# A change to a kernel

A Trainium2 kernel in raw Bass. Each change is traced through the code before it is run; then its result is given, and at the end why.

## The inputs

From the reference program:

~~~python
kernel_name = 'mk_decoder_preln_d2_seqx_r4_218c71'
~~~

The reference program's inputs, by name, type and shape:

~~~text
x: float32 [16, 256, 256]
ctx_1024: float32 [16, 256, 256]
fside_Bx1xSxS2_0: float32 [16, 1, 256, 256]
L0_attn_Wq: float32 [16, 256, 64]
L0_attn_Wk: float32 [16, 256, 64]
L0_attn_Wv: float32 [16, 256, 64]
L0_attn_Wo: float32 [16, 64, 256]
L0_attn_bq: float32 [16, 64]
L0_attn_bk: float32 [16, 64]
L0_attn_bv: float32 [16, 64]
L0_attn_bo: float32 [256]
L0_xattn_Wq: float32 [1024, 256]
L0_xattn_Wk: float32 [1024, 256]
L0_xattn_Wv: float32 [1024, 256]
L0_xattn_Wo: float32 [256, 1024]
L0_ffn_norm_weight: float32 [256]
L0_ffn_gate_w: float32 [8, 256]
L0_ffn_w1: float32 [8, 512, 256]
L0_ffn_b1: float32 [8, 512]
L0_ffn_w2: float32 [8, 256, 512]
L0_ffn_b2: float32 [8, 256]
L1_attn_w_qkv: float32 [768, 256]
L1_attn_w_out: float32 [256, 256]
L1_xattn_Wq: float32 [256, 256]
L1_xattn_bq: float32 [256]
L1_xattn_Wk: float32 [256, 256]
L1_xattn_bk: float32 [256]
L1_xattn_Wv: float32 [256, 256]
L1_xattn_bv: float32 [256]
L1_ffn_w_q: float32 [256, 512]
L1_ffn_w_k: float32 [256, 512]
L1_ffn_w_gate: float32 [256, 64]
L1_ffn_value_experts: float32 [8, 8, 256, 64]
L1_ffn_output_experts: float32 [8, 8, 64, 256]
~~~

## The kernel

This version passes the check below. Parts that the changes do not touch are left out, as marked.

~~~python
from contextlib import ExitStack
import concourse.bass as bass
from concourse import mybir
ALU = mybir.AluOpType
ACT = mybir.ActivationFunctionType
F32 = mybir.dt.float32
F32R = mybir.dt.float32r
U32 = mybir.dt.uint32
X = mybir.AxisListType.X
P = 128
D = 256
DC = D // P
S = 256
ST = S // P
B = 16
TILES = B * ST
# ... lines 17 to 25 left out
def run_steps(eng, steps, stages, last_lag, ahead=0):
# ... lines 27 to 32 left out
    with eng.Fori(lead, B - 1) as b:
# ... lines 34 to 39 left out
    at = back % steps
# ... lines 41 to 48 left out
class Pieces:
    STAGES = 2
    WINDOW = 4
    def __init__(self, nc, ctx, tag, stage, list, groups=None):
        self.stage, self.list, self.groups = stage, list, groups
# ... lines 54 to 56 left out
        self.split = ctx.enter_context(nc.semaphore(f"{tag}_split"))
    def whole(self, n):
        _, _, place, src = self.list[n]
# ... lines 60 to 65 left out
    def load(self, eng, first, last):
        for n in range(first, min(last, len(self.list))):
            if n >= self.WINDOW and not self.groups:
                eng.wait_ge(self.split, n - self.WINDOW + 1)
            eng.dma_start(self.whole(n), self.list[n][3]).then_inc(self.arrival(n)[0], 16)
    def all_split(self, eng):
        eng.wait_ge(self.split, len(self.list))
    def load_rest(self, eng):
        self.load(eng, self.STAGES, len(self.list))
        self.all_split(eng)
    def round(self, nc, act, first, last):
        for n in range(first, min(last, len(self.list))):
            act.wait_ge(*self.arrival(n))
            nc.scalar.copy(self.list[n][0], self.whole(n)).then_inc(self.rounded, 1)
    def rest_by_pool(self, nc, pool, first, last):
        for n in range(first, min(last, len(self.list))):
            pool.wait_ge(self.rounded, n + 1)
            nc.gpsimd.tensor_tensor(self.list[n][1], self.whole(n), self.list[n][0].bitcast(F32),
                                    ALU.subtract).then_inc(self.split, 1)
    def rest(self, nc, dve, first, last):
        for n in range(first, min(last, len(self.list))):
            dve.wait_ge(self.rounded, n + 1)
            nc.vector.tensor_tensor(self.list[n][1], self.whole(n), self.list[n][0].bitcast(F32),
                                    ALU.subtract).then_inc(self.split, 1)
# ... lines 90 to 97 left out
def constants(nc, c, pieces, load_first):
    with nc.semaphore("s_zero") as filled, nc.semaphore("s_const") as const_ready, \
            nc.semaphore("s_stats") as stats, nc.sbuf_tensor("bn_first", [P, MEASURED, 6], F32) as bn_all, \
# ... lines 101 to 139 left out
        def _(dve):
# ... lines 141 to 149 left out
            for half, heads in ((c.half16, c.head16), (c.half16k, c.head16k)):
                nc.vector.tensor_reduce(half[:], heads[:].rearrange("p (r t) -> p t r", t=2), X, ALU.add)
# ... lines 152 to 168 left out
def attention(nc, c, tag, pieces, w, load_next, cross=False, causal=False, bias=None, bo=None):
# ... lines 170 to 174 left out
    with ExitStack() as ctx:
        sb = lambda name, shape, dt=F32: ctx.enter_context(nc.sbuf_tensor(f"{tag}_{name}", shape, dt))
# ... lines 177 to 238 left out
        def steps(eng, slot):
            run_steps(eng, PAIRS, slot, LAST)
# ... lines 241 to 260 left out
        def _(pe):
# ... lines 262 to 271 left out
            def project(g, s, b):
# ... lines 273 to 276 left out
                if not late(b, 1):
                    pe.wait_ge(pieces.split, s + 1)
# ... lines 279 to 292 left out
                if not late(b, 1):
                    pe.wait_ge(pieces.split, s + 2 - s % 2)
# ... lines 295 to 361 left out
        def _(dve):
# ... lines 363 to 394 left out
            def take_q(g, s):
# ... lines 396 to 404 left out
                else:
                    last = nc.vector.tensor_scalar(qT[:, s % 2, :], ps_q[:, 0:S], bias["q"][:, s:s + 1], 64 ** -0.5,
                                                   ALU.add, ALU.mult)
# ... lines 408 to 412 left out
            def row_max(g, s, j):
# ... lines 414 to 417 left out
                for i in range(ST):
                    n = (i + 1) * P if causal else S
                    add = c.causal[:, (ST - 1 - i) * P:(ST - 1 - i) * P + n] if causal else mask[:, i, :]
                    last = nc.vector.tensor_tensor_reduce(sm[:, j, i, 0:n], ps_s[j][:, i * S:i * S + n], add, -1.0,
                                                          3.0e38, ALU.add, ALU.min, nmx[:, j, i:i + 1])
# ... lines 423 to 435 left out
            def rest_z(g, s):
# ... lines 437 to 439 left out
                if bias is not None:
                    nc.vector.scalar_tensor_tensor(zT[1][:, s % 2, :], z, bias["v"][:, s:s + 1], high,
                                                   ALU.add, ALU.subtract).then_inc(zT_ready, 1)
                else:
                    nc.vector.tensor_tensor(zT[1][:, s % 2, :], z, high, ALU.subtract).then_inc(zT_ready, 1)
            def rest_inputs(b):
# ... lines 446 to 448 left out
                if isinstance(b, int) and b == 0 and not cross:
                    pieces.rest(nc, dve, 1, AHEAD)
                if cross:
# ... lines 452 to 454 left out
                    if isinstance(b, int) and b == 0:
                        pieces.rest(nc, dve, 1, AHEAD)
            def add_to_x(b):
                dve.wait_ge(projected, PAIRS * b + PAIRS)
                xb = c.x[:, bass.ds(b * ST, ST), :].rearrange("p a d -> p (a d)")
                nc.vector.tensor_tensor(xb, xb, ps_out[:], ALU.add).then_inc(out_read, 1)
            def add_bias(b):
                dve.wait_ge(out_read, b + 1)
                for i in range(ST):
                    xt = c.x[:, bass.ds(b * ST + i, 1), :].rearrange("p a d -> p (a d)")
                    last = nc.vector.tensor_tensor(xt, xt, bo[:], ALU.add)
# ... lines 466 to 472 left out
            def slot(b, s):
                if at := lagged(b, s, 5, PAIRS):
                    rest_z(at[0], at[1])
                if at := lagged(b, s, 0, PAIRS):
                    if not late(b, 1) and s:
                        pieces.rest(nc, dve, s + AHEAD - (s == 1), s + AHEAD + 1)
# ... lines 479 to 505 left out
            pieces.rest(nc, dve, 0, 1)
# ... lines 507 to 514 left out
        def _(act):
# ... lines 516 to 577 left out
            def slot(b, s):
                if at := lagged(b, s, 5, PAIRS):
                    take_z(at[0], at[1])
                if at := lagged(b, s, 0, PAIRS):
                    if not late(b, 1) and s:
                        pieces.round(nc, act, s + AHEAD - (s == 1), s + AHEAD + 1)
# ... lines 584 to 596 left out
            pieces.round(nc, act, 0, AHEAD)
# ... lines 598 to 600 left out
            steps(act, slot)
def routed_experts(nc, c, tag, pieces, w1, w2, gate_w, b1, b2, norm_w, load_next):
    E, HID, FC, TOPS = 8, 512, 4, 2
    NT = -(-(TOPS * TILES + E - 1) // 4) * 4
    WORDS, PER = NT // 4, 4
    Q = TOPS * TILES
    RT, RR, RY = 4, 4, 3
    GROUP = 8
    with ExitStack() as ctx:
        sb = lambda name, shape, dt=F32, room=ctx: room.enter_context(nc.sbuf_tensor(f"{tag}_{name}", shape, dt))
        ps = lambda name: ctx.enter_context(nc.psum_tensor(f"{tag}_{name}", [P, 512], F32))
        sem = lambda name: c.kept.enter_context(nc.semaphore(f"{tag}_{name}"))
        rstd = sb("rstd", [P, TILES])
        ms = sb("ms", [P, TILES])
        grow = sb("grow", [P, TILES])
        move = sb("move", [P, TILES])
        rms_eps = sb("rms_eps", [P, 1])
        wt, slot_at = c.wt, c.slot_at
        owner = sb("owner", [P, WORDS], U32)
        ids = sb("ids", [P, NT], U32)
        choosing = ExitStack()
        gating = ExitStack()
# ... lines 623 to 630 stand in the diff
        token_no = sb("token_no", [P, TILES], F32, choosing)
        tile_of = sb("tile_of", [P, Q], F32, choosing)
        row_of = sb("row_of", [P, Q], F32, choosing)
        logits = sb("logits", [P, TILES, E], F32, choosing)
        eq = sb("eq", [P, TILES, E], F32, choosing)
        one = sb("one", [P, TOPS, TILES, E], F32R, choosing)
        top = sb("top", [P, TOPS, TILES], F32, choosing)
        pick = sb("pick", [P, TILES], F32, choosing)
        diff = sb("diff", [P, TILES], F32, choosing)
        ex = sb("ex", [P, TILES], F32, choosing)
        ones_f = eq[:, 0:P // E, :].rearrange("p n e -> p (n e)")
        tri_f = eq[:, P // E:2 * P // E, :].rearrange("p n e -> p (n e)")
        ones = sb("ones", [P, P], F32R, choosing)
        tri = sb("tri", [P, P], F32R, choosing)
        run = [sb(f"run{n}", [P, Q // 2 + Q, E], F32, choosing) for n in range(2)]
        step128 = sb("step128", [P, TILES], F32, choosing)
        full = logits[:].rearrange("p n e -> p (n e)").rearrange("p (e k) -> p e k", e=E)
# ... lines 648 to 655 stand in the diff
        choosing.close()
        working = ExitStack()
        rows = sb("rows", [P, RR, D], F32, working)
        xT = [sb(f"xT{n}", [P, 2, DC, P], F32R, working) for n in range(2)]
        raw = sb("raw", [P, 2, HID], F32, working)
        h = sb("h", [P, 2, FC, P], F32, working)
        hT = [sb(f"hT{n}", [P, 2, FC, P], F32R, working) for n in range(2)]
        y = sb("y", [P, RY, D], F32, working)
        working.close()
        ps_x = [ps("ps_x0"), ps("ps_x1")]
        ps_h = [ps("ps_h0"), ps("ps_h1")]
        ps_t = [ps("ps_t0"), ps("ps_t1")]
        ps_y = [ps("ps_y0"), ps("ps_y1")]
        ps_l, ps_pre, ps_tot = ps_y[0], ps_t[0], ps_t[1]
        ps_ids = ps_y[1][:, 0:NT]
        root = sem("root")
        zeroed = sem("zeroed")
        t_out = [sem(f"t_out{n}") for n in range(2)]
        tile_hot = sem("tile_hot")
        hot_ready = sem("hot_ready")
        placed = sem("placed")
        t_ready = sem("t_ready")
        tT_ps = sem("tT_ps")
        tT_round = sem("tT_round")
        tT_ready = sem("tT_ready")
        gated = sem("gated")
        lT_ready = sem("lT_ready")
        l_ps = sem("l_ps")
        made = sem("made")
        made_pool = sem("made_pool")
        const_round = sem("const_round")
        ex_ready = sem("ex_ready")
        counted = sem("counted")
        rows_in = [sem(f"rows_in{n}") for n in range(RR)]
        xT_ps = sem("xT_ps")
        x_round = sem("x_round")
        x_ready = sem("x_ready")
        h_ps = sem("h_ps")
        raw_ready = sem("raw_ready")
        ht_ps = sem("ht_ps")
        gelu_done = sem("gelu_done")
        h_round = sem("h_round")
        hT_ready = sem("hT_ready")
        y_ps = sem("y_ps")
# ... lines 700 to 706 stand in the diff
        def all_stored(eng):
# ... lines 708 to 714 stand in the diff
            return regs, lambda n: ((words[n // PER] >> (4 * (n % PER))) & 7).with_bounds(min_val=0, max_val=E - 1)
        block = ctx.enter_context(nc.Block())
        @block.sync
        def _(sp):
            def store_t(b):
                sp.wait_ge(t_ready, b + 1)
                sp.dma_start(c.slots[ST * b:ST * b + ST].rearrange("n p d -> p n d"),
                             t[:, (ST * b) % RT:(ST * b) % RT + ST, :]).then_inc(t_out[b % 2], 16)
            pieces.load(sp, Pieces.STAGES, 4)
            for b in range(B):
                store_t(b)
                pieces.load(sp, 4 + b, 5 + b)
            pieces.all_split(sp)
            load_next(sp)
            def store_y(n):
                sp.wait_ge(y_ready, n + 1)
                sp.dma_start(c.y[n], y[:, n % RY, :]).then_inc(y_out[n % RY], 16)
            for n in range(NT):
                store_y(n)
            all_stored(sp)
        @block.gpsimd
        def _(pool):
            nc.gpsimd.memset(rms_eps[:], 1e-6).then_inc(root, 1)
            nc.gpsimd.memset(run[0][:, 0:Q // 2, :], 0.0).then_inc(zeroed, 1)
            nc.gpsimd.iota(rev[:], pattern=[[-1, E]], base=E, channel_multiplier=0,
                           allow_small_or_imprecise_dtypes=True).then_inc(made_pool, 1)
            nc.gpsimd.iota(row_no[:], pattern=[[1, P]], base=0, channel_multiplier=0,
                           allow_small_or_imprecise_dtypes=True).then_inc(made_pool, 1)
            nc.gpsimd.iota(block_no[:], pattern=[[1, NT]], base=0, channel_multiplier=0,
                           allow_small_or_imprecise_dtypes=True).then_inc(made_pool, 1)
            nc.gpsimd.iota(token_no[:], pattern=[[P, TILES]], base=0, channel_multiplier=1,
                           allow_small_or_imprecise_dtypes=True).then_inc(made_pool, 1)
            nc.gpsimd.iota(step128[:], pattern=[[P, TILES]], base=0, channel_multiplier=0,
                           allow_small_or_imprecise_dtypes=True).then_inc(made_pool, 1)
            for k in range(PER):
                nc.gpsimd.memset(power[:, :, k:k + 1], float(16 ** k)).then_inc(made_pool, 1)
            nc.gpsimd.memset(run[1][:, 0:Q // 2, :], 0.0).then_inc(made_pool, 1)
            for n in range(2):
                nc.gpsimd.memset(ends[n][:, 0:4], 0.0).then_inc(made_pool, 1)
            nc.gpsimd.memset(ones_f, 1.0).then_inc(made_pool, 1)
            pool.wait_ge(made_pool, 13)
            nc.gpsimd.affine_select(out=tri_f, in_=ones_f, compare_op=ALU.is_gt, fill=0.0, base=0,
# ... lines 757 to 765 stand in the diff
                pool.indirect_dma_start(rows[:, n % RR, :], None, c.slots.rearrange("n p d -> (n p) d"),
                                        bass.IndirectOffsetOnAxis(ap=ids[:, n:n + 1], axis=0)).then_inc(rows_in[n % RR], 16)
            for k in range(2):
                pool.wait_ge(t_out[k], 16 * B // 2)
            pool.wait_ge(made, PLACED)
            for n in range(RR):
                fetch_rows(n)
            for n in range(NT):
                if n + RR < NT:
                    fetch_rows(n + RR)
                pool.wait_ge(gelu_done, n + 1)
                if n >= 2:
                    pool.wait_ge(y_ps, n - 1)
                nc.gpsimd.tensor_copy(hT[0][:, n % 2], h[:, n % 2]).then_inc(h_round, 1)
        @block.tensor
        def _(pe):
            c.wait_weights(pe, tag)
            def turn_t(b):
                pe.wait_ge(t_ready, b + 1)
                if b >= 2:
                    pe.wait_ge(tT_ready, b - 1)
# ... lines 787 to 791 left out
            def gates(b):
                pe.wait_ge(tT_ready, b + 1)
                if b == 0:
                    pe.wait_ge(pieces.split, 1)
# ... lines 796 to 799 left out
                                    [a[:, b % 2, dc, :] for a in tT], dc == 0, dc == DC - 1)
                last.then_inc(gated, 1)
            def turn_gates(b):
                pe.wait_ge(lT_ready, b + 1)
                for i in range(ST):
                    n = ST * b + i
                    last = nc.tensor.transpose(ps_l[:, n * E:(n + 1) * E], lT[:, b % 2, i * P:(i + 1) * P], c.ident[0:E, 0:E])
                last.then_inc(l_ps, 1)
            for b in range(B + 2):
                if b < B:
                    turn_t(b)
                if 1 <= b <= B:
                    gates(b - 1)
                if b >= 2:
                    turn_gates(b - 2)
            pe.wait_ge(const_round, 2)
            pe.wait_ge(made, 13)
            nc.tensor.matmul(ps_tot[:], ones[:], one[:].rearrange("p r n e -> p (r n e)"), start=True, stop=True).then_inc(counted, 1)
            nc.tensor.matmul(ps_pre[:], tri[:], one[:].rearrange("p r n e -> p (r n e)"), start=True, stop=True).then_inc(counted, 1)
            for g in range(Q // GROUP):
                pe.wait_ge(hot_ready, g + 1)
                for i in range(GROUP):
# ... lines 822 to 829 stand in the diff
                    pe.wait_ge(x_ready, n - 1)
# ... lines 831 to 836 stand in the diff
                    pe.wait_ge(raw_ready, n - 1)
                e = owner_of(n)
                for dc in range(DC):
                    last = product3(nc, ps_h[n % 2][:], [a[:, n % 2, dc, :] for a in xT],
                                    [a[:, bass.ds(e, 1), dc, :].rearrange("p a h -> p (a h)") for a in w1], dc == 0, dc == DC - 1)
                last.then_inc(h_ps, 1)
            def turn_h(n):
                pe.wait_ge(raw_ready, n + 1)
                if n >= 2:
                    pe.wait_ge(gelu_done, n - 1)
                for f in range(FC):
                    last = nc.tensor.transpose(ps_t[n % 2][:, f * P:(f + 1) * P], raw[:, n % 2, f * P:(f + 1) * P], c.ident[:])
                last.then_inc(ht_ps, 1)
            def second(n):
                pe.wait_ge(hT_ready, n + 1)
                if n >= 2:
                    pe.wait_ge(y_ready, n - 1)
                e = owner_of(n)
                for f in range(FC):
# ... lines 856 to 862 stand in the diff
                if n < NT:
                    first(n)
                if 1 <= n <= NT:
                    turn_h(n - 1)
                if n >= 2:
                    second(n - 2)
            for r in regs:
                pe.free_register(r)
        @block.vector
        def _(dve):
            dve.wait_ge(root, 2)
            nc.vector.reciprocal(rstd[:], rstd[:]).then_inc(root, 1)
            dve.wait_ge(root, 3)
            nc.vector.tensor_tensor(ms[:], rstd[:], rstd[:], ALU.mult).then_inc(root, 1)
            dve.wait_ge(root, 4)
            nc.vector.tensor_tensor(ms[:], ms[:], c.mv[:, :, 1:2].rearrange("p a d -> p (a d)"), ALU.mult).then_inc(root, 1)
            dve.wait_ge(root, 6)
            nc.vector.reciprocal(ms[:], ms[:]).then_inc(root, 1)
            dve.wait_ge(root, 7)
            nc.vector.tensor_tensor(ms[:], ms[:], rstd[:], ALU.mult).then_inc(root, 1)
            dve.wait_ge(root, 8)
            def normal(n):
                return nc.vector.tensor_scalar(t[:, n % RT, :], xt(n), mean(n), ms[:, n:n + 1], ALU.subtract, ALU.mult)
            def normalise(b):
                if b >= 2:
                    dve.wait_ge(tT_ps, b - 1)
                    dve.wait_ge(t_out[b % 2], 16 * (b // 2))
                for i in range(ST):
                    last = normal(ST * b + i)
                last.then_inc(t_ready, 1)
            def rest_tT(b):
                dve.wait_ge(tT_round, b + 1)
                for dc in range(DC):
                    last = nc.vector.scalar_tensor_tensor(tT[1][:, b % 2, dc, :], ps_x[b % 2][:, dc * S:(dc + 1) * S], norm_w[:, dc:dc + 1],
                                                          tT[0][:, b % 2, dc, :].bitcast(F32), ALU.mult, ALU.subtract)
                last.then_inc(tT_ready, 1)
            normalise(0)
            c.wait_weights(dve, tag)
            normalise(1)
# ... lines 902 to 909 stand in the diff
                k += 1
                ins.then_inc(made, 1)
                dve.wait_ge(made, k)
            wide = lambda ap: ap.unsqueeze(2).broadcast_to([P, TILES, E])
            dve.wait_ge(l_ps, B)
            dve.wait_ge(made_pool, 14)
            dve.wait_ge(zeroed, 1)
            done(nc.vector.tensor_copy(flat(logits[:]), ps_l[:, 0:TILES * E]))
            def best(r):
                done(nc.vector.tensor_reduce(top[:, r, :], logits[:], X, ALU.max))
                done(nc.vector.tensor_tensor(eq[:], logits[:], wide(top[:, r, :]), ALU.is_equal))
                done(nc.vector.tensor_tensor(eq[:], eq[:], rev[:].unsqueeze(1).broadcast_to([P, TILES, E]), ALU.mult))
                done(nc.vector.tensor_reduce(pick[:], eq[:], X, ALU.max))
                done(nc.vector.tensor_tensor(one[:, r], eq[:], wide(pick[:]), ALU.is_equal))
            dve.wait_ge(const_round, 2)
            best(0)
            done(nc.vector.scalar_tensor_tensor(logits[:], one[:, 0].bitcast(F32), NEG_MIN, logits[:], ALU.mult, ALU.add))
            best(1)
            done(nc.vector.tensor_tensor(diff[:], top[:, 1, :], top[:, 0, :], ALU.subtract))
            dve.wait_ge(counted, 2)
            span = lambda n, shift: flat(run[n][:, Q // 2 - shift:Q // 2 - shift + Q, :])
            done(nc.vector.tensor_copy(span(0, 0), ps_tot[:]))
            shift, src = 1, 0
            while shift < Q:
                done(nc.vector.tensor_tensor(span(1 - src, 0), span(src, 0), span(src, shift), ALU.add))
                shift, src = 2 * shift, 1 - src
            total = run[src][:, Q // 2 + Q - 1:Q // 2 + Q, :].rearrange("p a e -> p (a e)")
            done(nc.vector.tensor_tensor(full, total.unsqueeze(2).broadcast_to([P, E, TILES]),
                                         step128[:].unsqueeze(1).broadcast_to([P, E, TILES]), ALU.is_gt))
            done(nc.vector.tensor_reduce(ends[0][:, 4:4 + E], full, X, ALU.add))
            done(nc.vector.tensor_scalar(first_row[:], ends[0][:, 4:4 + E], -1.0, None, ALU.mult))
            shift, side = 1, 0
            while shift < E:
                done(nc.vector.tensor_tensor(ends[1 - side][:, 4:4 + E], ends[side][:, 4:4 + E],
                                             ends[side][:, 4 - shift:4 - shift + E], ALU.add))
                shift, side = 2 * shift, 1 - side
            end = ends[side][:, 4:4 + E]
            done(nc.vector.tensor_tensor(first_row[:], first_row[:], end, ALU.add))
            done(nc.vector.tensor_scalar(first_row[:], first_row[:], float(P), None, ALU.mult))
            at = run[1 - src][:, Q // 2:Q // 2 + Q, :]
            done(nc.vector.tensor_tensor(flat(at), span(src, 0), ps_tot[:], ALU.subtract))
            done(nc.vector.tensor_tensor(flat(at), flat(at), ps_pre[:], ALU.add))
            done(nc.vector.tensor_tensor(at, at, first_row[:].unsqueeze(1).broadcast_to([P, Q, E]), ALU.add))
            done(nc.vector.tensor_tensor(at, at, one[:].rearrange("p r n e -> p (r n) e").bitcast(F32), ALU.mult))
            done(nc.vector.tensor_reduce(slot_f[:], at, X, ALU.add))
            done(nc.vector.tensor_scalar(tile_of[:], slot_f[:], 1.0 / P, -(P - 1) / (2.0 * P), ALU.mult, ALU.add))
            done(nc.vector.tensor_scalar(tile_of[:], tile_of[:], 1.5 * 2 ** 23, None, ALU.add))
            done(nc.vector.tensor_scalar(tile_of[:], tile_of[:], -1.5 * 2 ** 23, None, ALU.add))
            done(nc.vector.scalar_tensor_tensor(row_of[:], tile_of[:], -float(P), slot_f[:], ALU.mult, ALU.add))
            assert k == SLOTS, k
            for n in range(2):
                dve.wait_ge(t_out[n], 16 * B // 2)
            for g in range(Q // GROUP):
                if g >= 2:
                    dve.wait_ge(placed, g - 1)
                each = lambda ap, n: ap.unsqueeze(2).broadcast_to([P, GROUP, n])
# ... lines 966 to 986 stand in the diff
            done(nc.vector.reciprocal(wt[:, 0, :], wt[:, 0, :]))
            done(nc.vector.tensor_tensor(wt[:, 1, :], wt[:, 0, :], ex[:], ALU.mult))
# ... lines 989 to 995 stand in the diff
                    last = nc.vector.scalar_tensor_tensor(xT[1][:, n % 2, dc, :], ps_x[n % 2][:, dc * P:(dc + 1) * P], norm_w[:, dc:dc + 1],
                                                          xT[0][:, n % 2, dc, :].bitcast(F32), ALU.mult, ALU.subtract)
                last.then_inc(x_ready, 1)
            def take_raw(n):
                dve.wait_ge(h_ps, n + 1)
                if n >= 2:
                    dve.wait_ge(ht_ps, n - 1)
                nc.vector.tensor_copy(raw[:, n % 2, :], ps_h[n % 2][:]).then_inc(raw_ready, 1)
            def rest_h(n):
                dve.wait_ge(h_round, n + 1)
                nc.vector.tensor_tensor(hT[1][:, n % 2], h[:, n % 2], hT[0][:, n % 2].bitcast(F32), ALU.subtract).then_inc(hT_ready, 1)
            def take_y(n):
                dve.wait_ge(y_ps, n + 1)
                if n >= RY:
                    dve.wait_ge(y_out[n % RY], 16 * (n // RY))
# ... lines 1011 to 1016 stand in the diff
                if 2 <= n < NT + 2:
                    rest_h(n - 2)
                if n + 1 < NT:
                    rest_x(n + 1)
                if n < NT:
                    take_raw(n)
                if n < TILES:
                    nc.vector.tensor_scalar(xt(n), xt(n), grow[:, n:n + 1], move[:, n:n + 1], ALU.mult, ALU.subtract)
            for r in regs:
                dve.free_register(r)
        @block.scalar
        def _(act):
            nc.scalar.activation(rstd[:], c.mv[:, :, 1:2].rearrange("p a d -> p (a d)"), ACT.Sqrt, bias=c.eps[:]).then_inc(root, 1)
            act.wait_ge(root, 5)
            nc.scalar.activation(ms[:], ms[:], ACT.Sqrt, bias=rms_eps[:]).then_inc(root, 1)
            c.wait_weights(act, tag)
            pieces.round(nc, act, 0, 1)
            def take_lT(b):
                act.wait_ge(gated, b + 1)
                if b >= 2:
                    act.wait_ge(l_ps, b - 1)
                nc.scalar.copy(lT[:, b % 2, :], ps_h[b % 2][0:E, 0:S]).then_inc(lT_ready, 1)
            for b in range(B):
                act.wait_ge(tT_ps, b + 1)
                if b >= 2:
                    act.wait_ge(gated, b - 1)
                for dc in range(DC):
                    last = nc.scalar.mul(tT[0][:, b % 2, dc, :], ps_x[b % 2][:, dc * S:(dc + 1) * S], norm_w[:, dc:dc + 1])
# ... lines 1045 to 1060 stand in the diff
                    act.wait_ge(h_ps, n - 1)
                for dc in range(DC):
                    last = nc.scalar.mul(xT[0][:, n % 2, dc, :], ps_x[n % 2][:, dc * P:(dc + 1) * P], norm_w[:, dc:dc + 1])
                last.then_inc(x_round, 1)
            def gelu(n):
                act.wait_ge(ht_ps, n + 1)
                if n >= 2:
                    act.wait_ge(hT_ready, n - 1)
                at = owner_of(n) * FC
                for f in range(FC):
                    last = nc.scalar.activation(h[:, n % 2, f, :], ps_t[n % 2][:, f * P:(f + 1) * P], ACT.Gelu,
# ... lines 1072 to 1077 stand in the diff
                if n >= 1:
                    gelu(n - 1)
            for r in regs:
                act.free_register(r)
def small_heads(nc, c, tag, w_qk, w_v, load_next, softmax, bq=None, bk=None, bv=None, w_out=None):
    TOPS = 2
    STEPS, J, HD, W = 4, 4, 16, 32
    V_LAG = 3 if softmax else 2
    B_LAG = V_LAG + 1
    LAST = B_LAG if softmax else B_LAG + 2
    SW = ST * S if softmax else 3 * P
    def step_heads(wide, s):
        return wide[:, (s // 2) * P:(s // 2 + 1) * P].rearrange("p (j t e) -> p j t e", j=J, t=2)[:, :, s % 2, :]
    with ExitStack() as ctx:
        sb = lambda name, shape: ctx.enter_context(nc.sbuf_tensor(f"{tag}_{name}", shape, F32))
        ps = lambda name: ctx.enter_context(nc.psum_tensor(f"{tag}_{name}", [P, 512], F32))
        def sem(name):
            s = ctx.enter_context(nc.semaphore(f"{tag}_{name}"))
            if not softmax:
                c.spent_l1.append(s)
            return s
        rstd = sb("rstd", [P, TILES])
# ... lines 1100 to 1103 left out
        split = sb("split", [P, 2, S])
# ... lines 1105 to 1192 left out
        if not softmax:
            @block.gpsimd
            def _(pool):
# ... lines 1196 to 1210 left out
                def add_experts(b):
                    for i in range(ST):
# ... lines 1213 to 1219 left out
                        nc.gpsimd.tensor_tensor(xt, xt, fetched[:, i, 0, :], ALU.add).then_inc(half_sum, 1)
                        pool.wait_ge(weighted, TOPS * (n - ST) + 2)
                        pool.wait_ge(half_sum, n + 1)
                        nc.gpsimd.tensor_tensor(xt, xt, fetched[:, i, 1, :], ALU.add).then_inc(summed, 1)
# ... lines 1224 to 1228 left out
        else:
            @block.gpsimd
            def _(pool):
# ... lines 1232 to 1239 left out
                def apart(g, s, b):
# ... lines 1241 to 1244 left out
                    nc.gpsimd.tensor_scalar(split[:, s % 2, :], qk[:, s // 2, 0, :], c.half16[:, s % 2:s % 2 + 1], None,
                                            ALU.mult).then_inc(split_ready, 1)
                def fill_v(g, s, b):
# ... lines 1248 to 1251 left out
                    for i in range(ST):
                        last = nc.gpsimd.tensor_tensor(vp[:, s, i, :, 0:HD], step_heads(v_all[:, i, :], s), step_heads(bv[:], s), ALU.add)
# ... lines 1254 to 1267 left out
        def _(pe):
# ... lines 1269 to 1299 left out
            def scores(g, s):
# ... lines 1301 to 1307 left out
                for i in range(ST):
                    for j in range(J):
                        rows = slice(32 * j, 32 * j + 32)
                        still = split[rows, s % 2, i * P:(i + 1) * P]
# ... lines 1312 to 1394 left out
        def _(dve):
# ... lines 1396 to 1404 left out
            def add_first():
                for i in range(ST):
                    xt = c.x[:, i, :]
                    dve.wait_ge(gathered[i], 16 * TOPS)
                    nc.vector.scalar_tensor_tensor(xt, fetched[:, i, 0, :], c.wt[:, 0, i:i + 1], xt, ALU.mult,
                                                   ALU.add).then_inc(half_sum, 1)
                    dve.wait_ge(half_sum, i + 1)
                    nc.vector.scalar_tensor_tensor(xt, fetched[:, i, 1, :], c.wt[:, 1, i:i + 1], xt, ALU.mult,
                                                   ALU.add).then_inc(summed, 1)
# ... lines 1414 to 1431 left out
            def features(g, s, b):
# ... lines 1433 to 1436 left out
                nc.vector.scalar_tensor_tensor(qk[:, s // 2].rearrange("p w s -> p (w s)"), ps_p[:], 0.0, low[:],
                                               ALU.max, ALU.add).then_inc(qk_ready, 1)
# ... lines 1439 to 1445 left out
            def row_max(g, s, j):
# ... lines 1447 to 1449 left out
                nc.vector.tensor_reduce(nmx[:, j, :], ps_s[j][:].rearrange("p (i s) -> p i s", i=ST), X, ALU.max,
# ... lines 1451 to 1461 left out
            def finish(g, s, b):
# ... lines 1463 to 1477 left out
                for i in range(ST):
                    last = nc.vector.tensor_tensor(dst(i), z[:, i, :, 0:HD],
                                                   inv[:, i, :].unsqueeze(2).broadcast_to([P, J, HD]), ALU.mult)
                last.then_inc(o_ready, 1)
                if softmax:
# ... lines 1483 to 1485 left out
                    nc.vector.tensor_tensor(xs, xs, o[:], ALU.add).then_inc(added, 1)
            def add_output(b):
                dve.wait_ge(out_ps, b + 1)
                xb = c.x[:, bass.ds(b * ST, ST), :].rearrange("p a d -> p (a d)")
                nc.vector.tensor_tensor(xb, xb, ps_t[0][:], ALU.add).then_inc(added, 1)
# ... lines 1491 to 1542 left out
        def _(act):
# ... lines 1544 to 1575 left out
            def apart(g, s, b):
# ... lines 1577 to 1579 left out
                nc.scalar.mul(split[:, s % 2, :], qk[:, s // 2, 1, :], c.half16k[:, s % 2:s % 2 + 1]).then_inc(split_ready, 1)
# ... lines 1581 to 1636 left out
def gated_heads(nc, c, tag, pieces, w_qk, qk_halves, w_gate, w_val, w_out, load_own):
    STEPS, E, HEADS, LAST, OUT_LAG = 4, 8, 8, 5, 4
# ... lines 1639 to 1642 left out
    with ExitStack() as ctx:
        sb = lambda name, shape, dt=F32: ctx.enter_context(nc.sbuf_tensor(f"{tag}_{name}", shape, dt))
# ... lines 1645 to 1689 left out
        made = sem("made")
# ... lines 1691 to 1721 left out
        def _(sp):
# ... lines 1723 to 1741 left out
            pieces.load(sp, 12, len(pieces.list))
# ... lines 1743 to 1752 left out
        def _(pool):
# ... lines 1754 to 1756 left out
            nc.gpsimd.memset(one[:], 0.0).then_inc(made, 1)
            nc.gpsimd.memset(sel, 0.0).then_inc(made, 1)
            pool.wait_ge(made, 2)
            nc.gpsimd.affine_select(out=sel, in_=sel, compare_op=ALU.not_equal, fill=1.0, base=0,
                                    pattern=[[-1, E], [-E, 2], [0, 64]], channel_multiplier=1).then_inc(made, 1)
            for s in range(STEPS):
                nc.gpsimd.tensor_copy(oneT[:, s, :], one[:].rearrange("p i s n -> p (i s n)")).then_inc(made, 1)
            pool.wait_ge(made, 3)
            nc.gpsimd.tensor_copy(spread[:], sel).then_inc(made, 1)
        @block.tensor
        def _(pe):
# ... lines 1768 to 1804 left out
            def project_v(g, s, k, b):
# ... lines 1806 to 1810 left out
                if not late(b, 1) and i == 0:
                    pe.wait_ge(pieces.split, 2 * s + j + 1)
# ... lines 1813 to 1854 left out
            def spread_one(g, s, k, b, batches):
                if late(g, 1) or k:
                    pe.wait_ge(zgT_ready, K * g + k)
                if s == 0 and k == 0:
                    pe.wait_ge(made, MADE)
# ... lines 1860 to 1865 left out
            def output(g, s, k, b):
# ... lines 1867 to 1869 left out
                if not late(b, 1) and k % 2 == 0:
                    pe.wait_ge(pieces.split, HEADS + 2 * s + k // 2 + 1)
# ... lines 1872 to 1908 left out
        def _(dve):
# ... lines 1910 to 1923 left out
            def choose(b):
                k = 0
                def done(ins):
                    nonlocal k
                    k += 1
                    ins.then_inc(pick_s, 1)
                    dve.wait_ge(pick_s, PICKS * b + k)
                wide = lambda a: a[:].unsqueeze(2).broadcast_to([P, ST * HEADS, E])
                dve.wait_ge(gate_exp, b + 1)
                done(nc.vector.tensor_scalar(gate[:], gate[:], 1.0, None, ALU.add))
                if late(b, 1):
                    dve.wait_ge(top_kept, STEPS * b)
                done(nc.vector.tensor_reduce(top[:], gate[:], X, ALU.min))
# ... lines 1937 to 1940 left out
                done(nc.vector.tensor_reduce(best[:], eq[:], X, ALU.max))
# ... lines 1942 to 1958 left out
            def gate_v(g, s, k):
# ... lines 1960 to 1963 left out
                nc.vector.tensor_tensor(gv[:, k % 2], ps_v[i][:].rearrange("p (k e) -> p k e", e=E),
                                        gm[:, i * HEADS + 2 * s + j, :].unsqueeze(1).broadcast_to([P, 64, E]), ALU.mult).then_inc(v_gated, 1)
            def sum_v(g, s, k):
# ... lines 1967 to 1970 left out
                nc.vector.tensor_reduce(v[:, s, i, 64 * j:64 * j + 64], gv[:, k % 2], X,
                                        ALU.add).then_inc(v_ready, 1)
            def row_max(g, s, j):
# ... lines 1974 to 1977 left out
                for i in range(ST):
                    n = (i + 1) * P
                    add = c.causal_min[:, (ST - 1 - i) * P:(ST - 1 - i) * P + n]
                    last = nc.vector.tensor_tensor_reduce(sm[:, j, keys(i)], ps_s[j][:, i * S:i * S + n], add, -1.0,
                                                          3.0e38, ALU.add, ALU.min, nmx[:, j, i:i + 1])
# ... lines 1983 to 1997 left out
            def gate_z(g, s, k):
# ... lines 1999 to 2002 left out
                for r in range(2):
                    last = nc.vector.tensor_tensor(zgT[:, k % 2, r], zT[:, s % 2, r, :].bitcast(F32).unsqueeze(1).broadcast_to([P, 2, S]),
                                                   ps_g[:].rearrange("p (n s) -> p n s", n=2), ALU.mult)
                last.then_inc(zgT_ready, 1)
            def add_to_x(b):
# ... lines 2008 to 2010 left out
                nc.vector.tensor_tensor(xb, xb, ps_out[:], ALU.add).then_inc(added, 1)
            def slot(b, s):
# ... lines 2013 to 2017 left out
                for k in range(K):
# ... lines 2019 to 2034 left out
                    if not late(b, 2) and k < 2:
                        n = 2 * (STEPS * b + s) + AHEAD + k
                        pieces.rest(nc, dve, n, n + 1)
# ... lines 2038 to 2049 left out
            pieces.rest(nc, dve, 0, 1)
            rest_x(0)
            pieces.rest(nc, dve, 1, AHEAD)
            dve.wait_ge(made, MADE)
# ... lines 2054 to 2056 left out
        def _(act):
# ... lines 2058 to 2103 left out
            def slot(b, s):
# ... lines 2105 to 2109 left out
                if not late(b, 2):
                    n = 2 * (STEPS * b + s) + AHEAD
                    pieces.round(nc, act, n, n + 2)
# ... lines 2113 to 2123 left out
                if not late(b, WHOLE) and b == WHOLE - 1 and s >= 2:
                    act.wait_ge(pieces.split, len(pieces.list))
# ... lines 2126 to 2128 left out
            pieces.round(nc, act, 0, AHEAD)
            take_xT(0)
            act.wait_ge(made, MADE)
# ... lines 2132 to 2171 left out
def program(nc, dram, mid, slots, y, out):
# ... lines 2173 to 2180 left out
    with ExitStack() as ctx:
        c.kept = ctx
        sb = lambda name, shape: ctx.enter_context(nc.sbuf_tensor(name, shape, F32))
# ... lines 2184 to 2203 left out
        def load(eng, tag, dst, src):
            eng.dma_start(dst, src).then_inc(loads[tag][0], 16)
# ... lines 2206 to 2208 left out
        c.wait_weights = lambda eng, tag: eng.wait_ge(loads[tag][0], loads[tag][1])
        def weights(ctx, tag, **shapes):
            w = {k: ctx.enter_context(nc.sbuf_tensor(f"{tag}_weights_{k}", [P, *shape], F32)) for k, shape in shapes.items()}
            def fetch(eng):
                for k in w:
# ... lines 2214 to 2216 left out
                    load(eng, tag, w[k][:], src)
# ... lines 2218 to 2220 left out
        def halves(ctx, name, shape):
            rounded = ctx.enter_context(nc.sbuf_tensor(f"{name}_rounded", [P, *shape], F32R))
            arriving = ExitStack()
            whole = arriving.enter_context(nc.sbuf_tensor(f"{name}_whole", [P, *shape], F32))
            arriving.close()
            return [rounded, ctx.enter_context(nc.sbuf_tensor(f"{name}_rest", [P, *shape], F32R)), whole]
        staging = ExitStack()
        small = staging.enter_context(nc.sbuf_tensor("small", [P, Pieces.STAGES * PIECE], F32))
        staging.close()
        qk_rounded = ctx.enter_context(nc.sbuf_tensor("f1_qk_rounded", [P, 4, 2, DC, P], F32R))
        room_x = ctx.enter_context(ExitStack())
        c.x = room_x.enter_context(nc.sbuf_tensor("x_sb", [P, TILES, D], F32))
        stage = small[:].rearrange("p (n m) -> p n m", n=Pieces.STAGES)
        pieces = {tag: Pieces(nc, ctx, tag, stage, []) for tag in ("a0", "c0", "f1")}
        pieces["f0"] = Pieces(nc, ctx, "f0", stage, [], (range(1), range(1, 2), range(2, 5), range(5, 8), range(8, 12), range(12, 17)))
        def attention_pieces(tag, w):
            src = dram[f"{tag}_w"]
            pieces[tag].list += [(w[0][:, n], w[1][:, n], w[2][:, n], src[:, n]) for n in range(8)]
        pieces["c0"].list += [(None, None, None, dram["c0_w"][:, n]) for n in range(Pieces.STAGES)]
        def load_c0(sp):
            pieces["c0"].load(sp, 0, Pieces.STAGES)
        with ExitStack() as room:
            c.causal = room.enter_context(nc.sbuf_tensor("causal", [P, 2 * P], F32))
# ... lines 2244 to 2252 left out
        pieces["c0"].list.clear()
# ... lines 2254 to 2257 left out
        pieces["f0"].list += [(None, None, None, src) for src in f0_src]
        room_f0 = ctx.enter_context(ExitStack())
# ... lines 2260 to 2263 left out
        with ExitStack() as room:
# ... lines 2265 to 2274 left out
        with ExitStack() as room:
# ... lines 2276 to 2281 left out
            pieces["f0"].list[:] = [(*place, src) for place, src in zip(places, f0_src)]
            routed_experts(nc, c, "f0", pieces["f0"], w1[:2], w2[:2], gate[:2], f0["b1"], f0["b2"], f0["norm"], load_l1)
        room_f0.close()
        f1_src = [flat(dram[name][:, n]) for name in ("f1_val", "f1_out") for n in range(8)]
        pieces["f1"].list += [(None, None, None, src) for src in f1_src]
        with ExitStack() as room:
# ... lines 2288 to 2292 left out
        room_x.close()
        f1_gate, load_f1_gate = weights(ctx, "f1", gate=[DC, 64])
        whole = ExitStack()
        f1_qk, load_f1_qk = weights(whole, "f1", qk=[4, 2, DC, P])
        whole.close()
# ... lines 2298 to 2303 left out
        pieces["f1"].list[:] = [(*(flat(t[:, n % 8]) for t in w), src)
# ... lines 2305 to 2322 left out
~~~

## The check

Each version is built for the chip and then run in the instruction-level simulator with its race detector on. The run must end, and the outputs must be finite and agree with the reference within bounds. A version can fail by a data race, a semaphore race, a deadlock, NaN or inf, wrong values, a read of memory that it has not written, or a refusal by the build. The simulator fills memory that was never written with NaN and refuses most reads of bytes that still belong to an earlier tile.

## Change 1, to the kernel above

~~~diff
--- before.py
+++ after.py
@@ -623,8 +623,14 @@
         t = sb("t", [P, RT, D], F32, gating)
         tT = [sb(f"tT{n}", [P, 2, DC, S], F32R, gating) for n in range(2)]
         gating.close()
-        hot_row = sb("hot_row", [P, 2, GROUP, P], F32, choosing)
-        hot_tile = sb("hot_tile", [P, 2, GROUP, NT], F32, choosing)
+        counting = ExitStack()
+        tile_no = sb("tile_no", [P, NT, E - 1], F32, counting)
+        counting.close()
+        hot_row = sb("hot_row", [P, 2, GROUP, P], F32R, choosing)
+        marking = ExitStack()
+        marks = sb("marks", [P, 2, GROUP, NT], F32, marking)
+        marking.close()
+        hot_tile = sb("hot_tile", [P, 2, GROUP, NT], F32R, choosing)
         rev = sb("rev", [P, E], F32, choosing)
         row_no = sb("row_no", [P, P], F32, choosing)
         block_no = sb("block_no", [P, NT], F32, choosing)
@@ -648,8 +654,7 @@
         ends = [sb(f"ends{n}", [P, 4 + E], F32, choosing) for n in range(2)]
         first_row = sb("first_row", [P, E], F32, choosing)
         slot_f = sb("slot_f", [P, Q], F32, choosing)
-        tile_no = hot_row[:, 1].rearrange("p g m -> p (g m)")[:, 0:NT * (E - 1)].rearrange("p (n e) -> p n e", e=E - 1)
-        owner_f = hot_tile[:, 1, 0, :]
+        owner_f = marks[:, 1, 0, :]
         power = sb("power", [P, WORDS, PER], F32, choosing)
         word_f = sb("word_f", [P, WORDS], F32, choosing)
         lT = run[1][0:E, Q // 2:Q // 2 + 2 * S // E, :].rearrange("p n e -> p (n e)").rearrange("p (k s) -> p k s", k=2)
@@ -700,7 +705,7 @@
         y_ready = sem("y_ready")
         y_out = [sem(f"y_out{n}") for n in range(RY)]
         CHOICES = 49
-        SLOTS, PLACED = 37, 38
+        SLOTS, PLACED, OWNED = 37, 38, 43
         xt = lambda n: c.x[:, n:n + 1, :].rearrange("p a d -> p (a d)")
         mean = lambda n: c.mv[:, n:n + 1, 0:1].rearrange("p a d -> p (a d)")
         flat = lambda ap: ap.rearrange("p a b -> p (a b)")
@@ -708,7 +713,7 @@
             for k in range(RY):
                 eng.wait_ge(y_out[k], 16 * len(range(k, NT, RY)))
         def owners(eng):
-            eng.wait_ge(made, CHOICES)
+            eng.wait_ge(made, OWNED)
             regs = [eng.alloc_register(f"{tag}_owner{n}") for n in range(WORDS)]
             eng.load(regs, owner[0:1, :])
             words = [eng.snap(r, min_val=0, max_val=16 ** PER - 1) for r in regs]
@@ -757,9 +762,6 @@
                                     pattern=[[1, P]], channel_multiplier=-1).then_inc(made_pool, 1)
             for spent in c.spent:
                 pool.sem_clear(spent)
-            pool.wait_ge(t_ready, B)
-            pool.wait_ge(pieces.split, 1)
-            pieces.rest_by_pool(nc, pool, 1, len(pieces.list))
             def fetch_rows(n):
                 if n >= RR:
                     pool.wait_ge(xT_ps, n - RR + 1)
@@ -822,8 +824,6 @@
                     last = nc.tensor.matmul(ps_ids, hot_row[:, g % 2, i, :], hot_tile[:, g % 2, i, :],
                                             start=(g == 0 and i == 0), stop=(g == Q // GROUP - 1 and i == GROUP - 1))
                 last.then_inc(placed, 1)
-            regs, owner_of = owners(pe)
-            pe.wait_ge(pieces.split, len(pieces.list))
             def turn_rows(n):
                 pe.wait_ge(rows_in[n % RR], 16 * (n // RR + 1))
                 if n >= 2:
@@ -831,6 +831,9 @@
                 for dc in range(DC):
                     last = nc.tensor.transpose(ps_x[n % 2][:, dc * P:(dc + 1) * P], rows[:, n % RR, dc * P:(dc + 1) * P], c.ident[:])
                 last.then_inc(xT_ps, 1)
+            turn_rows(0)
+            regs, owner_of = owners(pe)
+            pe.wait_ge(pieces.split, len(pieces.list))
             def first(n):
                 pe.wait_ge(x_ready, n + 1)
                 if n >= 2:
@@ -856,7 +859,6 @@
                     last = product3(nc, ps_y[n % 2][:, 0:D], [a[:, n % 2, f, :] for a in hT],
                                     [a[:, bass.ds(e, 1), f, :].rearrange("p a d -> p (a d)") for a in w2], f == 0, f == FC - 1)
                 last.then_inc(y_ps, 1)
-            turn_rows(0)
             for n in range(NT + 2):
                 if n + 1 < NT:
                     turn_rows(n + 1)
@@ -902,8 +904,11 @@
             pieces.rest(nc, dve, 0, 1)
             for b in range(B):
                 rest_tT(b)
+                if b >= 2:
+                    pieces.rest(nc, dve, b - 1, b)
                 if b + 2 < B:
                     normalise(b + 2)
+            pieces.rest(nc, dve, B - 1, len(pieces.list))
             k = 0
             def done(ins):
                 nonlocal k
@@ -966,21 +971,22 @@
                 every = lambda ap, n: ap.unsqueeze(1).broadcast_to([P, GROUP, n])
                 at = slice(g * GROUP, (g + 1) * GROUP)
                 token = slice(g * GROUP % TILES, g * GROUP % TILES + GROUP)
-                nc.vector.tensor_tensor(hot_tile[:, g % 2], each(tile_of[:, at], NT), every(block_no[:], NT),
+                nc.vector.tensor_tensor(marks[:, g % 2], each(tile_of[:, at], NT), every(block_no[:], NT),
                                         ALU.is_equal).then_inc(tile_hot, 1)
                 nc.vector.tensor_tensor(hot_row[:, g % 2], each(row_of[:, at], P), every(row_no[:], P), ALU.is_equal)
                 dve.wait_ge(tile_hot, g + 1)
-                nc.vector.tensor_tensor(hot_tile[:, g % 2], hot_tile[:, g % 2], each(token_no[:, token], NT),
+                nc.vector.tensor_tensor(hot_tile[:, g % 2], marks[:, g % 2], each(token_no[:, token], NT),
                                         ALU.mult).then_inc(hot_ready, 1)
             dve.wait_ge(placed, Q // GROUP)
             done(nc.vector.tensor_copy(ids[:], ps_ids))
             assert k == PLACED, k
-            done(nc.vector.tensor_tensor(tile_no, block_no[:].unsqueeze(2).broadcast_to([P, NT, E - 1]),
+            done(nc.vector.tensor_tensor(tile_no[:], block_no[:].unsqueeze(2).broadcast_to([P, NT, E - 1]),
                                          end[:, 0:E - 1].unsqueeze(1).broadcast_to([P, NT, E - 1]), ALU.is_ge))
-            done(nc.vector.tensor_reduce(owner_f, tile_no, X, ALU.add))
+            done(nc.vector.tensor_reduce(owner_f, tile_no[:], X, ALU.add))
             done(nc.vector.tensor_tensor(flat(power[:]), flat(power[:]), owner_f, ALU.mult))
             done(nc.vector.tensor_reduce(word_f[:], power[:], X, ALU.add))
             done(nc.vector.tensor_copy(owner[:], word_f[:]))
+            assert k == OWNED, k
             done(nc.vector.tensor_copy(slot_at[:].rearrange("p r n -> p (r n)"), slot_f[:]))
             dve.wait_ge(ex_ready, 1)
             done(nc.vector.tensor_scalar(wt[:, 0, :], ex[:], 1.0, None, ALU.add))
@@ -989,7 +995,6 @@
             done(nc.vector.tensor_scalar(grow[:], rstd[:], 1.0, None, ALU.add))
             done(nc.vector.tensor_tensor(move[:], c.mv[:, :, 0:1].rearrange("p a d -> p (a d)"), rstd[:], ALU.mult))
             assert k == CHOICES, k
-            regs, owner_of = owners(dve)
             def rest_x(n):
                 dve.wait_ge(x_round, n + 1)
                 for dc in range(DC):
@@ -1011,6 +1016,7 @@
                 nc.vector.tensor_tensor(y[:, n % RY, :], ps_y[n % 2][:, 0:D],
                                         b2[:, bass.ds(owner_of(n) * D, D)], ALU.add).then_inc(y_ready, 1)
             rest_x(0)
+            regs, owner_of = owners(dve)
             for n in range(NT + 3):
                 if n >= 3:
                     take_y(n - 3)
@@ -1045,16 +1051,15 @@
                 last.then_inc(tT_round, 1)
                 if b >= 1:
                     take_lT(b - 1)
-                if b % 2:
-                    pieces.round(nc, act, 1 + b // 2, 2 + b // 2)
+                if b >= 2:
+                    pieces.round(nc, act, b - 1, b)
             take_lT(B - 1)
+            pieces.round(nc, act, B - 1, len(pieces.list))
             act.wait_ge(made_pool, 14)
             nc.scalar.copy(ones[:], ones_f).then_inc(const_round, 1)
             nc.scalar.copy(tri[:], tri_f).then_inc(const_round, 1)
             act.wait_ge(made, 13)
             nc.scalar.activation(ex[:], diff[:], ACT.Exp).then_inc(ex_ready, 1)
-            pieces.round(nc, act, 1 + B // 2, len(pieces.list))
-            regs, owner_of = owners(act)
             def round_x(n):
                 act.wait_ge(xT_ps, n + 1)
                 if n >= 2:
@@ -1072,6 +1077,7 @@
                                                 bias=b1[:, bass.ds(at + f, 1)])
                 last.then_inc(gelu_done, 1)
             round_x(0)
+            regs, owner_of = owners(act)
             for n in range(NT + 1):
                 if n + 1 < NT:
                     round_x(n + 1)
~~~

### Trace

1. Hunks in order.
 - Buffers: `tile_no` becomes its own tensor in `counting`, closed before `hot_row`. `marks` sits in `marking`, closed before `hot_tile`. `hot_row` and `hot_tile` become F32R.
 - `owner_f` becomes `marks[:, 1, 0, :]`.
 - `OWNED = 43`; `owners` waits `made >= OWNED` instead of `CHOICES`.
 - Pool: waits on `t_ready` and `pieces.split` and the call `rest_by_pool` are removed.
 - PE: `turn_rows(0)` moves ahead of `owners(pe)` and the wait on `pieces.split`.
 - DVE: takes pieces 1 to 16 through `rest`, one per batch from b=2, the remainder after the loop.
 - DVE marking writes `marks`, then `hot_tile` from `marks`; `tile_no[:]` replaces the view; `assert k == OWNED`; `owners(dve)` moves after `rest_x(0)`.
 - ACT: one `round` per batch from b=2, the remainder after `take_lT(B - 1)`; `owners(act)` moves after `round_x(0)`.

2. Piece counts. The f0 groups are `range(1)` up to `range(12,17)`, so 17 pieces. ACT rounds piece 0 first, then piece b-1 for b=2..15 (1..14), then 15 and 16. DVE's `rest` takes 0, then 1..14, then 15 and 16. All 17 `split` increments come from DVE in order, so `pe.wait_ge(pieces.split, len(pieces.list))` and `all_split` are met.

3. Does the new DVE wait on `rounded` close a cycle? At b=2, `rest(1, 2)` needs `rounded >= 2`, which ACT gives in its b=2 trip after `take_lT(1)`. That needs `gated >= 2`, from PE's `gates(1)`, which needs `tT_ready >= 2` from `rest_tT(1)`, already issued. PE reaches `gates(1)` after `turn_t(2)`, which needs `t_ready >= 3`, from `normalise(2)` in DVE's trip b=0. At b=9, piece 8 belongs to group 8..11, loaded in SP trips 4..7 after `store_t(7)`, which needs `normalise(7)`, in DVE's trip 5. At b=13, piece 12 needs loads up to piece 16, after `store_t(12)`, made ready in DVE trip 10. At b=15, `gates(14)` follows `turn_t(15)`, with `normalise(15)` done in trip 13. No cycle. The lines of `arrival` are left out; the groups' own loads all precede these waits.

4. In-place halves. In `halves`, `whole` is closed before the rest tensor is taken, so they share bytes, and `rest` subtracts element on element. Changing the engine from Pool to DVE leaves that access as it was, ordered by `dve.wait_ge(self.rounded, n + 1)`.

5. `made` count. `SLOTS` is 37, the `ids` copy makes 38. Then `tile_no` 39, `owner_f` 40, product with `power` 41, `word_f` 42, `owner` 43. `OWNED = 43` names the completed copy of `owner`, and DVE passes `dve.wait_ge(made, k)` after each. Registers therefore load a finished `owner`. `CHOICES` still ends at 49 as no counted line was added or removed.

6. Layout, offsets in bytes per partition from the base where `gating` begins, as the code's closing of stacks intends. NT = -(-71 // 4) * 4 = 72.
 - Gating: `t` 0..4096, `tT` 4096..12288.
 - Choosing: `tile_no` 72·7·4 = 2016 bytes at 0..2016, closed; `hot_row` 2·8·128·4 = 8192 at 0..8192; `marks` and `hot_tile` 2·8·72·4 = 4608 at 8192..12800.
 - Working, opened after `choosing.close()`: `rows` 4·256·4 = 4096 at 0..4096; `xT` 4096..8192; `raw` 8192..12288; `h` 12288..16384.
 So `tile_no` lies on `rows[:, 0]` (0..1024) and `rows[:, 1]` (1024..2048). The old view, `hot_row[:, 1]`, began at 4096, outside `rows`.

7. Is `marks` over `hot_tile` safe? At g=0 `marks[:, 0]` is written, `dve.wait_ge(tile_hot, 1)` passes, then `hot_tile[:, 0]` is written from the same addresses, element on element. At g=2 the slot is reused after `dve.wait_ge(placed, 1)`, so PE's reads of group 0 are over. At g=7 the wait is `placed >= 6`, covering group 5. `owner_f` is written after `dve.wait_ge(placed, Q // GROUP)`, when all reads of `hot_tile` are over. Its bytes, 10496..10784, fall on `raw`, whose first write needs `h_ps`, thus `x_ready`, thus DVE's `rest_x(0)`, later on DVE. This holds.

8. F32R one-hots. Both matmul operands become F32R, as `ones` and `one` are already. `hot_row` holds 0 and 1; `hot_tile` holds 0 or a token number up to 31·128 + 127 = 4095, which takes 12 significant bits. The Trainium skill does not say how many bits F32R keeps, so this remains a small open risk for values, not a finding.

9. Is `tile_no` ordered against the gathers into `rows`? Pool runs:
 `pool.wait_ge(made, PLACED)`
 `for n in range(RR): fetch_rows(n)`
 with PLACED = 38. For n < 4, `fetch_rows` has no wait on `xT_ps`, and it issues `pool.indirect_dma_start(rows[:, n % RR, :], ...)`. DVE raises `made` to 38 with the `ids` copy, passes its own wait at 38, and then issues
 `done(nc.vector.tensor_tensor(tile_no[:], ...is_ge))`
 and `done(nc.vector.tensor_reduce(owner_f, tile_no[:], X, ALU.add))`.
 Both sides are released by the same value 38. The gathers for n=0 and n=1 write bytes 0..2048 while DVE writes and reads 0..2016. Pool waits for neither `made >= 39` nor 40, and DVE does not wait on `rows_in` before these lines. Could the removed Pool waits have ordered it? They were on `t_ready` and `split`, met earlier, so no. Nothing closes this: the write to `tile_no` is unordered with the write to `rows`, and so is the reduce. The Trainium skill's overview states that engines synchronize only through semaphores, and that unsynchronised access to the same memory is a hazard.

10. Effect. If the gather lands between the two DVE lines, `owner_f` is summed from row data; if `tile_no` lands later, rows 0 and 1 hold zeros and ones. The race detector needs only the missing order.

11. The other moved starts. PE's `turn_rows(0)` waits on `rows_in[0]` at 16 and writes `ps_x[0]`, whose last gating reader precedes `made` 38 on DVE, and on ACT precedes the DVE `rest_tT` through `tT_round`. `round_x(0)` writes `xT[0]` at 4096 up, formerly `hot_row[:, 1]`, after `xT_ps`, hence after `placed` was complete. `h` is written by `gelu(0)` behind `x_ready`, after all of DVE's choices. `rest_x(0)` uses no register, so `owners(dve)` may follow it. These close.

12. Weighing. The collision of `tile_no` with `rows[:, 0]` and `rows[:, 1]` exists on every schedule, since no semaphore orders it; wrong values would come after it and depend on timing. The F32R width ranks below. The forecast is a data race between the indirect DMA into `rows` and the DVE accesses of `tile_no`.

Verdict before the run: it fails with a data race (chance of passing: 6 in 100).

### Result

The version failed with a data race.

~~~text
RaceCondition: Single-core race (core 0)
WRITE(f0_rows) without proper synchronization with prior op WRITE(f0_tile_no) which is DVE instruction #4555, but this WRITE is only synchronized with DVE instructions through #4554. The current op is SDMA packets on SWDGE queue 0 (qPoolDynamic) engines 0,1,2,3,4,5,6,7,8,9,10,11,12,13,14,15 (#0 on engine 0).
Prior Instruction I-13310 : DVE TensorTensor wait:S[f0_made]>=38 out=[dt.float32@f0_tile_no_set:[[504, 128], [1, 504]]] in=[dt.float32@f0_block_no_set:[[72, 128], [1, 72], [0, 7]], dt.float32@f0_ends1_set+4:[[12, 128], [0, 72], [1, 7]]] op=AluOpType.is_ge  update:S[f0_made]++1
Current Instruction I-6721 :  PL DMACopy out=[dt.float32@f0_rows_set:[[1024, 128], [1, 256]]] in=[dt.float32@f0_token_rows_set:[[256, 4096], [1, 256]], dt.uint32@f0_ids_set:[[72, 128], [1, 1]], R[Pool_last_index_6719]] queue=qPoolDynamic mode=Copy oob_is_err=True cce_op=AluOpType.bypass single_packet=False ant_dge_precooked=False  update:S[f0_rows_in0]+=16
~~~

## Trying a fix

Step 9 found it. The current op is a Pool gather, signalling `f0_rows_in0`; prior instruction I-13310 is the `is_ge` write of `f0_tile_no`, DVE #4555, released by `f0_made` at 38. Putting `tile_no` in `marks[:, 0]` frees the bytes of `rows` without delaying the gathers.

~~~diff
--- before.py
+++ after.py
@@ -624,7 +624,4 @@
         tT = [sb(f"tT{n}", [P, 2, DC, S], F32R, gating) for n in range(2)]
         gating.close()
-        counting = ExitStack()
-        tile_no = sb("tile_no", [P, NT, E - 1], F32, counting)
-        counting.close()
         hot_row = sb("hot_row", [P, 2, GROUP, P], F32R, choosing)
         marking = ExitStack()
@@ -655,4 +652,5 @@
         first_row = sb("first_row", [P, E], F32, choosing)
         slot_f = sb("slot_f", [P, Q], F32, choosing)
+        tile_no = marks[:, 0].rearrange("p g m -> p (g m)")[:, 0:NT * (E - 1)].rearrange("p (n e) -> p n e", e=E - 1)
         owner_f = marks[:, 1, 0, :]
         power = sb("power", [P, WORDS, PER], F32, choosing)
@@ -981,7 +979,7 @@
             done(nc.vector.tensor_copy(ids[:], ps_ids))
             assert k == PLACED, k
-            done(nc.vector.tensor_tensor(tile_no[:], block_no[:].unsqueeze(2).broadcast_to([P, NT, E - 1]),
+            done(nc.vector.tensor_tensor(tile_no, block_no[:].unsqueeze(2).broadcast_to([P, NT, E - 1]),
                                          end[:, 0:E - 1].unsqueeze(1).broadcast_to([P, NT, E - 1]), ALU.is_ge))
-            done(nc.vector.tensor_reduce(owner_f, tile_no[:], X, ALU.add))
+            done(nc.vector.tensor_reduce(owner_f, tile_no, X, ALU.add))
             done(nc.vector.tensor_tensor(flat(power[:]), flat(power[:]), owner_f, ALU.mult))
             done(nc.vector.tensor_reduce(word_f[:], power[:], X, ALU.add))
~~~

The view takes 504 of the 576 floats in `marks[:, 0]`, apart from `owner_f` in slot 1. All `placed` counts precede its write, so PE has finished with `hot_tile`. Its bytes later serve `raw`, first written by DVE after these reads. No count or allocation grows. The remaining risk is a fault the race hid, chiefly token numbers up to 4095 passing through F32R; this weighs less than the closed ordering. Chance of passing: 85 in 100.

The patched version passed the check.

The run confirms that `tile_no` in `marks[:, 0]` ends the reported race and that no other fault shows in the simulator; the patched version was not run on a chip. The patch cures the fault: it moves the scratch off the gathers' target and adds no wait. It gives up only the separate `tile_no` tensor. The early gathers and moved starts stay, though no run tested those hunks alone.

## Why change 1 failed

The deciding rule is in the overview page of the Trainium skill: engines synchronise only through semaphores, and unsynchronised access to the same memory is a real hazard.

Before the change, `tile_no` lay in `hot_row[:, 1]`, on `xT[0]`. ACT wrote that only after `owners(act)` had waited for `CHOICES`. A chip could sum row data into `owner_f` or feed ones and zeros as rows, depending on timing (not run).

The trace in hindsight. Step 9 decided it and holds: "Both sides are released by the same value 38", on top of step 6's layout. The message confirms the pair for n=0; the pair with n=1 and the reduce against the gathers are not named there.

Step 9's list of the removed Pool waits is short: the dropped `rest_by_pool` also waited on `rounded`. ACT raised `rounded` without waiting for `made` past 13, so that wait would not have ordered the pair either. Recounted and right: 17 pieces, `made` 43 at the `owner` copy, NT = 72, eight marking groups, token numbers up to 4095.

Step 3 rested on the left-out `arrival`, and said so. The doubt in step 8 over F32R one-hots is settled for the simulator: the patched version keeps `hot_row` and `hot_tile` in F32R and passes. It also keeps the moved `rest` calls and the earlier `turn_rows(0)` and `round_x(0)`.

To carry over. When a scratch tensor is moved to another offset in a region that a later phase reuses, recompute which later tensor lies on its bytes, and check that this tensor's first write is ordered after the scratch's last use. An asynchronous gather released by an earlier count of the same semaphore, with nothing else to order it, is not.
